# Input quantisation split into three stages over the steps of a tile, with its own scratch and in-place bitcast intermediates in the grid rounding

A Trainium2 kernel in raw Bass, reviewed for correctness before it was run.

## The reference

~~~python
import numpy as np
import jax
import jax.numpy as jnp
def _softmax(x, axis=-1):
    return jax.nn.softmax(x, axis=axis)
def _gelu(x):
    return jax.nn.gelu(x, approximate=True)
def _silu(x):
    return jax.nn.silu(x)
def _sigmoid(x):
    return jax.nn.sigmoid(x)
def _layernorm(x, axis=-1, eps=1e-05):
    m = jnp.mean(x, axis=axis, keepdims=True)
    v = jnp.var(x, axis=axis, keepdims=True)
    return (x - m) / jnp.sqrt(v + eps)
def _scatter_add(tgt, idx, src, axis=0):
    return tgt.at[idx].add(src)
def _segment_sum(src, seg, n):
    return jax.ops.segment_sum(src, seg, n)
kernel_name = 'mk_flamingo_gated_d1_seqx_r8_eac5cc'
def setup_inputs(seed: int=0):
    np.random.seed(seed)
    _w = jnp.asarray
    def _rec_inputs():
        import jax
        import jax.numpy as jnp
        _rk = jax.random.key(seed)
        x = -4.161e-06 + 1 * jax.random.normal(jax.random.fold_in(_rk, 1), (16, 64, 256), jnp.float32)
        _lenS = 64 - jax.random.randint(jax.random.fold_in(_rk, 7), (16,), 0, max(1, 64 // 4) + 1, jnp.int32)
        _lenS2 = 64 - jax.random.randint(jax.random.fold_in(_rk, 8), (16,), 0, max(1, 64 // 4) + 1, jnp.int32)
        _ctx_2048P = jax.random.normal(jax.random.fold_in(_rk, 11), (16, 16, 256), jnp.float32)
        _ctx_2048c = jax.random.dirichlet(jax.random.fold_in(_rk, 511), 0.3 * jnp.ones((16,), jnp.float32), (16, 64))
        _ctx_2048t = jnp.einsum('bsk,bkd->bsd', _ctx_2048c, _ctx_2048P)
        _ctx_2048t = _ctx_2048t * jax.lax.rsqrt(jnp.mean(jnp.square(_ctx_2048t)) + 1e-12) * 0.953939
        ctx_2048 = -0.000192764 + 0.999654 * (_ctx_2048t + 0.3 * jax.random.normal(jax.random.fold_in(_rk, 611), (16, 64, 256), jnp.float32))
        _g = jax.random.normal(jax.random.fold_in(_rk, 9001), (2, 1), jnp.float32)
        _g = jnp.sign(_g) * jnp.maximum(jnp.abs(_g), 1.0) + (_g == 0) * 1.0
        g_xattn = _g[0]
        g_ffn = _g[1]
        return (x, ctx_2048, g_xattn, g_ffn)
    x, ctx_2048, g_xattn, g_ffn = _rec_inputs()
    def _L0_xattn_setup():
        import jax, jax.numpy as jnp
        import numpy as np
        FP8_MAX = 448.0
        EPS = 1e-05
        def _fp8_roundtrip(x):
            return x.astype(jnp.float8_e4m3fn).astype(jnp.float32)
        def _div_clamp_fp8(x, scale):
            y = jnp.clip(x.astype(jnp.float32) / scale, -FP8_MAX, FP8_MAX)
            y = y.astype(jnp.bfloat16).astype(jnp.float32)
            return _fp8_roundtrip(y)
        def _ln(x, w, b):
            mu = jnp.mean(x, axis=-1, keepdims=True)
            var = jnp.mean(jnp.square(x - mu), axis=-1, keepdims=True)
            return (x - mu) * jax.lax.rsqrt(var + EPS) * w + b
        def _fp8_linear_pertensor(x, wq, w_scale, in_scale):
            xq = _div_clamp_fp8(x, in_scale)
            return jnp.einsum('bsi,oi->bso', xq * in_scale, wq) * w_scale
        def _gqa(q, k, v):
            scale = 1.0 / np.sqrt(q.shape[-1])
            scores = jnp.einsum('bsghd,btgd->bghst', q, k) * scale
            p = jax.nn.softmax(scores, axis=-1)
            return jnp.einsum('bghst,btgd->bsghd', p, v)
        key = jax.random.key(seed)
        ks = jax.random.split(key, 8)
        B, S, SC, H, NH, G, D = (2, 256, 64, 256, 16, 8, 128)
        def qw(k, out_f, in_f):
            w = jax.random.normal(k, (out_f, in_f), jnp.float32) * 0.02
            sc = jnp.max(jnp.abs(w)) / FP8_MAX
            return (_fp8_roundtrip(w / sc), sc.astype(jnp.float32))
        wq, wq_s = qw(ks[0], NH * D, H)
        wqx, wqx_s = qw(ks[1], NH * D, H)
        wk, wk_s = qw(ks[2], G * D, H)
        wv, wv_s = qw(ks[3], G * D, H)
        wproj, wp_s = qw(ks[4], H, 2 * NH * D)
        return {'hidden_states': jax.random.normal(ks[5], (B, S, H), jnp.float32), 'cond': jax.random.normal(ks[6], (B, SC, H), jnp.float32), 'ln_w': jnp.ones((H,), jnp.float32), 'ln_b': jnp.zeros((H,), jnp.float32), 'wq': wq, 'wq_scale': wq_s, 'q_in_scale': jnp.full((H,), 0.05, jnp.float32), 'wqx': wqx, 'wqx_scale': wqx_s, 'qx_in_scale': jnp.full((H,), 0.05, jnp.float32), 'wk': wk, 'wk_scale': wk_s, 'k_in_scale': jnp.full((H,), 0.05, jnp.float32), 'wv': wv, 'wv_scale': wv_s, 'v_in_scale': jnp.full((H,), 0.05, jnp.float32), 'w_kv_x': jax.random.normal(ks[7], (2 * G * D, H), jnp.float32) * 0.02, 'qln_w': jnp.ones((D,), jnp.float32), 'qln_b': jnp.zeros((D,), jnp.float32), 'kln_w': jnp.ones((D,), jnp.float32), 'kln_b': jnp.zeros((D,), jnp.float32), 'qxln_w': jnp.ones((D,), jnp.float32), 'qxln_b': jnp.zeros((D,), jnp.float32), 'kxln_w': jnp.ones((D,), jnp.float32), 'kxln_b': jnp.zeros((D,), jnp.float32), 'wproj': wproj, 'proj_w_scale': wp_s, 'proj_in_scale': jnp.asarray(0.05, jnp.float32), 'proj_smooth': jnp.full((2 * NH * D,), 0.05, jnp.float32)}
    _L0_xattn_all = _L0_xattn_setup()
    _L0_xattn_in = {k: v for k, v in _L0_xattn_all.items() if k in ('ln_w', 'ln_b', 'wq', 'wq_scale', 'q_in_scale', 'wqx', 'wqx_scale', 'qx_in_scale', 'wk', 'wk_scale', 'k_in_scale', 'wv', 'wv_scale', 'v_in_scale', 'w_kv_x', 'qln_w', 'qln_b', 'kln_w', 'kln_b', 'qxln_w', 'qxln_b', 'kxln_w', 'kxln_b', 'wproj', 'proj_w_scale', 'proj_in_scale', 'proj_smooth')}
    del _L0_xattn_all
    def _L0_ffn_setup():
        import jax, jax.numpy as jnp
        import numpy as np
        DIM = 256
        EXPERT_DIM = 128
        N_EXPERTS = 16
        TOPK = 2
        N_SHARED = 1
        B, T = (4, 256)
        key = jax.random.key(seed)
        ks = jax.random.split(key, 9)
        s = 0.02
        return {'x': jax.random.normal(ks[0], (B, T, DIM), jnp.float32), 'router_w': jax.random.normal(ks[1], (N_EXPERTS, DIM), jnp.float32) * s, 'router_bias': jnp.zeros((N_EXPERTS,), jnp.float32), 'Wu': jax.random.normal(ks[2], (N_EXPERTS, DIM, EXPERT_DIM), jnp.float32) * s, 'Wg': jax.random.normal(ks[3], (N_EXPERTS, DIM, EXPERT_DIM), jnp.float32) * s, 'Wd': jax.random.normal(ks[4], (N_EXPERTS, EXPERT_DIM, DIM), jnp.float32) * s, 'Su': jax.random.normal(ks[5], (N_SHARED, DIM, EXPERT_DIM * TOPK), jnp.float32) * s, 'Sg': jax.random.normal(ks[6], (N_SHARED, DIM, EXPERT_DIM * TOPK), jnp.float32) * s, 'Sd': jax.random.normal(ks[7], (N_SHARED, EXPERT_DIM * TOPK, DIM), jnp.float32) * s}
    _L0_ffn_all = _L0_ffn_setup()
    _L0_ffn_in = {k: v for k, v in _L0_ffn_all.items() if k in ('router_w', 'router_bias', 'Wu', 'Wg', 'Wd', 'Su', 'Sg', 'Sd')}
    del _L0_ffn_all
    return {'x': x, 'ctx_2048': ctx_2048, 'g_xattn': g_xattn, 'g_ffn': g_ffn, 'L0_xattn_ln_w': _L0_xattn_in['ln_w'], 'L0_xattn_ln_b': _L0_xattn_in['ln_b'], 'L0_xattn_wq': _L0_xattn_in['wq'], 'L0_xattn_wq_scale': _L0_xattn_in['wq_scale'], 'L0_xattn_q_in_scale': _L0_xattn_in['q_in_scale'], 'L0_xattn_wqx': _L0_xattn_in['wqx'], 'L0_xattn_wqx_scale': _L0_xattn_in['wqx_scale'], 'L0_xattn_qx_in_scale': _L0_xattn_in['qx_in_scale'], 'L0_xattn_wk': _L0_xattn_in['wk'], 'L0_xattn_wk_scale': _L0_xattn_in['wk_scale'], 'L0_xattn_k_in_scale': _L0_xattn_in['k_in_scale'], 'L0_xattn_wv': _L0_xattn_in['wv'], 'L0_xattn_wv_scale': _L0_xattn_in['wv_scale'], 'L0_xattn_v_in_scale': _L0_xattn_in['v_in_scale'], 'L0_xattn_w_kv_x': _L0_xattn_in['w_kv_x'], 'L0_xattn_qln_w': _L0_xattn_in['qln_w'], 'L0_xattn_qln_b': _L0_xattn_in['qln_b'], 'L0_xattn_kln_w': _L0_xattn_in['kln_w'], 'L0_xattn_kln_b': _L0_xattn_in['kln_b'], 'L0_xattn_qxln_w': _L0_xattn_in['qxln_w'], 'L0_xattn_qxln_b': _L0_xattn_in['qxln_b'], 'L0_xattn_kxln_w': _L0_xattn_in['kxln_w'], 'L0_xattn_kxln_b': _L0_xattn_in['kxln_b'], 'L0_xattn_wproj': _L0_xattn_in['wproj'], 'L0_xattn_proj_w_scale': _L0_xattn_in['proj_w_scale'], 'L0_xattn_proj_in_scale': _L0_xattn_in['proj_in_scale'], 'L0_xattn_proj_smooth': _L0_xattn_in['proj_smooth'], 'L0_ffn_router_w': _L0_ffn_in['router_w'], 'L0_ffn_router_bias': _L0_ffn_in['router_bias'], 'L0_ffn_Wu': _L0_ffn_in['Wu'], 'L0_ffn_Wg': _L0_ffn_in['Wg'], 'L0_ffn_Wd': _L0_ffn_in['Wd'], 'L0_ffn_Su': _L0_ffn_in['Su'], 'L0_ffn_Sg': _L0_ffn_in['Sg'], 'L0_ffn_Sd': _L0_ffn_in['Sd']}
def reference(x, ctx_2048, g_xattn, g_ffn, L0_xattn_ln_w, L0_xattn_ln_b, L0_xattn_wq, L0_xattn_wq_scale, L0_xattn_q_in_scale, L0_xattn_wqx, L0_xattn_wqx_scale, L0_xattn_qx_in_scale, L0_xattn_wk, L0_xattn_wk_scale, L0_xattn_k_in_scale, L0_xattn_wv, L0_xattn_wv_scale, L0_xattn_v_in_scale, L0_xattn_w_kv_x, L0_xattn_qln_w, L0_xattn_qln_b, L0_xattn_kln_w, L0_xattn_kln_b, L0_xattn_qxln_w, L0_xattn_qxln_b, L0_xattn_kxln_w, L0_xattn_kxln_b, L0_xattn_wproj, L0_xattn_proj_w_scale, L0_xattn_proj_in_scale, L0_xattn_proj_smooth, L0_ffn_router_w, L0_ffn_router_bias, L0_ffn_Wu, L0_ffn_Wg, L0_ffn_Wd, L0_ffn_Su, L0_ffn_Sg, L0_ffn_Sd):
    import jax
    import jax.numpy as jnp
    def _L0_xattn_ref(hidden_states, cond, ln_w, ln_b, wq, wq_scale, q_in_scale, wqx, wqx_scale, qx_in_scale, wk, wk_scale, k_in_scale, wv, wv_scale, v_in_scale, w_kv_x, qln_w, qln_b, kln_w, kln_b, qxln_w, qxln_b, kxln_w, kxln_b, wproj, proj_w_scale, proj_in_scale, proj_smooth):
        import jax, jax.numpy as jnp
        import numpy as np
        FP8_MAX = 448.0
        EPS = 1e-05
        def _fp8_roundtrip(x):
            return x.astype(jnp.float8_e4m3fn).astype(jnp.float32)
        def _div_clamp_fp8(x, scale):
            y = jnp.clip(x.astype(jnp.float32) / scale, -FP8_MAX, FP8_MAX)
            y = y.astype(jnp.bfloat16).astype(jnp.float32)
            return _fp8_roundtrip(y)
        def _ln(x, w, b):
            mu = jnp.mean(x, axis=-1, keepdims=True)
            var = jnp.mean(jnp.square(x - mu), axis=-1, keepdims=True)
            return (x - mu) * jax.lax.rsqrt(var + EPS) * w + b
        def _fp8_linear_pertensor(x, wq, w_scale, in_scale):
            xq = _div_clamp_fp8(x, in_scale)
            return jnp.einsum('bsi,oi->bso', xq * in_scale, wq) * w_scale
        def _gqa(q, k, v):
            scale = 1.0 / np.sqrt(q.shape[-1])
            scores = jnp.einsum('bsghd,btgd->bghst', q, k) * scale
            p = jax.nn.softmax(scores, axis=-1)
            return jnp.einsum('bghst,btgd->bsghd', p, v)
        b, s, _ = hidden_states.shape
        sc = cond.shape[1]
        d = qln_w.shape[0]
        nh = wq.shape[0] // d
        g = wk.shape[0] // d
        hpg = nh // g
        ln_out = _ln(hidden_states, ln_w, ln_b)
        q = _fp8_linear_pertensor(ln_out, wq, wq_scale, q_in_scale).reshape(b, s, g, hpg, d)
        q = _ln(q, qln_w, qln_b)
        k = _fp8_linear_pertensor(ln_out, wk, wk_scale, k_in_scale).reshape(b, s, g, d)
        k = _ln(k, kln_w, kln_b)
        v = _fp8_linear_pertensor(ln_out, wv, wv_scale, v_in_scale).reshape(b, s, g, d)
        core = _gqa(q, k, v).reshape(b, s, nh * d)
        qx = _fp8_linear_pertensor(ln_out, wqx, wqx_scale, qx_in_scale).reshape(b, s, g, hpg, d)
        qx = _ln(qx, qxln_w, qxln_b)
        kvx = jnp.einsum('bsi,oi->bso', cond, w_kv_x)
        kx, vx = jnp.split(kvx, 2, axis=-1)
        kx = _ln(kx.reshape(b, sc, g, d), kxln_w, kxln_b)
        vx = vx.reshape(b, sc, g, d)
        xout = _gqa(qx, kx, vx).reshape(b, s, nh * d)
        cat = jnp.concatenate([core, xout], axis=-1)
        catq = _div_clamp_fp8(cat, proj_smooth)
        return jnp.einsum('bsi,oi->bso', catq, wproj) * (proj_in_scale * proj_w_scale)
    def _L0_ffn_ref(x, router_w, router_bias, Wu, Wg, Wd, Su, Sg, Sd):
        import jax, jax.numpy as jnp
        import numpy as np
        DIM = 256
        EXPERT_DIM = 128
        N_EXPERTS = 16
        TOPK = 2
        N_SHARED = 1
        B, T = (4, 256)
        Bx, Tx, D = x.shape
        flat = x.reshape(Bx * Tx, D)
        logits = flat @ router_w.T
        scores = jax.nn.softmax(logits, axis=-1)
        _, topk_idx = jax.lax.top_k(logits + router_bias, TOPK)
        topk_scores = jnp.take_along_axis(scores, topk_idx, axis=-1)
        topk_scores = topk_scores / topk_scores.sum(-1, keepdims=True)
        combine = jnp.einsum('nk,nke->ne', topk_scores, jax.nn.one_hot(topk_idx, N_EXPERTS, dtype=scores.dtype))
        out = jnp.zeros_like(flat)
        for e in range(N_EXPERTS):
            h = jax.nn.silu(flat @ Wu[e]) * (flat @ Wg[e])
            out = out + combine[:, e:e + 1] * (h @ Wd[e])
        for s in range(N_SHARED):
            out = out + jax.nn.silu(flat @ Su[s]) * (flat @ Sg[s]) @ Sd[s]
        return out.reshape(Bx, Tx, D)
    x = x + jnp.tanh(g_xattn[0]) * _L0_xattn_ref(_layernorm(x, axis=-1), ctx_2048, L0_xattn_ln_w, L0_xattn_ln_b, L0_xattn_wq, L0_xattn_wq_scale, L0_xattn_q_in_scale, L0_xattn_wqx, L0_xattn_wqx_scale, L0_xattn_qx_in_scale, L0_xattn_wk, L0_xattn_wk_scale, L0_xattn_k_in_scale, L0_xattn_wv, L0_xattn_wv_scale, L0_xattn_v_in_scale, L0_xattn_w_kv_x, L0_xattn_qln_w, L0_xattn_qln_b, L0_xattn_kln_w, L0_xattn_kln_b, L0_xattn_qxln_w, L0_xattn_qxln_b, L0_xattn_kxln_w, L0_xattn_kxln_b, L0_xattn_wproj, L0_xattn_proj_w_scale, L0_xattn_proj_in_scale, L0_xattn_proj_smooth)
    x = x + jnp.tanh(g_ffn[0]) * _L0_ffn_ref(_layernorm(x, axis=-1), L0_ffn_router_w, L0_ffn_router_bias, L0_ffn_Wu, L0_ffn_Wg, L0_ffn_Wd, L0_ffn_Su, L0_ffn_Sg, L0_ffn_Sd)
    return x
_drawn_inputs = setup_inputs
def setup_inputs(seed=0):
    import zlib
    import numpy as np
    out = dict(_drawn_inputs(seed))
    spreads = {'L0_xattn_ln_w': (1.0, 0.6),
     'L0_xattn_ln_b': (0.0, 0.319),
     'L0_xattn_q_in_scale': (0.05000000074505806, 0.6),
     'L0_xattn_qx_in_scale': (0.05000000074505806, 0.6),
     'L0_xattn_k_in_scale': (0.05000000074505806, 0.6),
     'L0_xattn_v_in_scale': (0.05000000074505806, 0.6),
     'L0_xattn_qln_w': (1.0, 0.6),
     'L0_xattn_qln_b': (0.0, 0.8),
     'L0_xattn_kln_w': (1.0, 0.6),
     'L0_xattn_kln_b': (0.0, 0.8),
     'L0_xattn_qxln_w': (1.0, 0.6),
     'L0_xattn_qxln_b': (0.0, 0.8),
     'L0_xattn_kxln_w': (1.0, 0.6),
     'L0_xattn_kxln_b': (0.0, 0.8),
     'L0_xattn_proj_smooth': (0.05000000074505806, 0.559),
     'L0_ffn_router_bias': (0.0, 0.8)}
    factors = {'L0_ffn_router_w': 7.644,
     'L0_ffn_Wu': 7.144,
     'L0_ffn_Wg': 7.051,
     'L0_ffn_Wd': 7.026,
     'L0_ffn_Su': 3.617,
     'L0_ffn_Sg': 3.564,
     'L0_ffn_Sd': 3.567}
    for name, (base, spread) in spreads.items():
        noise = np.random.default_rng([zlib.crc32(name.encode()), seed]).standard_normal(out[name].shape)
        drawn = base * np.exp(spread * noise) if base else spread * noise
        out[name] = jnp.asarray(drawn.astype(out[name].dtype))
    for name, factor in factors.items():
        out[name] = (out[name] * factor).astype(out[name].dtype)
    return out
~~~

## The kernel before

This version passed the check below.

Parts that the change does not touch are left out, as marked.

~~~python
from contextlib import ExitStack
import numpy as np
import concourse.bass as bass
from concourse import mybir
F32 = mybir.dt.float32
F16 = mybir.dt.float16
BF16 = mybir.dt.bfloat16
U16 = mybir.dt.uint16
U32 = mybir.dt.uint32
ALU = mybir.AluOpType
ACT = mybir.ActivationFunctionType
AX = mybir.AxisListType
P = 128
NB, S, H = 16, 64, 256
TOK = NB * S
NT = TOK // P
HC = H // P
D = 128
NH, G = 16, 8
NE, TOPK, FE = 16, 2, 128
NSH = 2
NX = NE + NSH
EPS = 1e-5
FP8_MAX = 448.0
SCORE_SCALE = 1.0 / float(np.sqrt(D))
WKV_SCALE = 64.0
WF_SCALE = 16.0
NROW = 3 * NE + 1
COL = {}
# ... lines 30 to 36 left out
NCOL = _n
BANKS = [("k", 0), ("q", 0), ("q", 1), ("v", 0),
# ... lines 39 to 41 left out
XORDER = ("k", "q", "v", "qx")
FOLDS = [(kind, b, c) for group in (BANKS[0:4], BANKS[4:8], BANKS[8:12], BANKS[12:16])
         for kind, b in group for c in range(2)]
NFOLD = len(FOLDS) // 4
ON_PE = [0]
for _kind, _b, _c in FOLDS:
    ON_PE.append(ON_PE[-1] + (_kind != "vx"))
def ge(eng, sem, value):
    if isinstance(value, int) and value <= 0:
        return
    eng.wait_ge(sem, value)
def live(n, back):
    return not isinstance(n, int) or 0 <= n - back < 4 * NT
def run_steps(eng, step, between={}):
# ... lines 56 to 60 left out
    for n in range(4 * (NT - 1), 4 * NT + 4):
        between.get(n, lambda: None)()
        step(n // 4, n % 4)
def build(nc, x, cols, rowc, ident, cen, sel, ctxT, wkvN, wqN, wkN, wvN, wqxN, wpT, rwT, wffn, out):
    ctx = ExitStack()
    with ctx:
        def sb(name, shape, dt):
            return ctx.enter_context(nc.sbuf_tensor(name, shape, dt))
        def bank(name):
            return ctx.enter_context(nc.psum_tensor(name, [P, 512], F32))
        def sem(name):
            return ctx.enter_context(nc.semaphore(name))
        NU = 4
        NHT = NT // 2
        XW = 4 * HC * P
# ... lines 76 to 83 left out
        colv = sb("colv", [P, NCOL], F32)
        rowv = sb("rowv", [P, 2 * NE], F32)
        idf = sb("idf", [P, P], F32)
        cenf = sb("cenf", [P, P], F32)
        cenb = sb("cenb", [P, P], BF16)
        idb0 = sb("idb0", [P, P], BF16)
        arena = sb("arena", [P, 32768], F16)
        xq = arena[:, 0:NT * XW]
        NW = {"k": G * D, "q": NH * D, "v": G * D, "qx": NH * D}
        whi, wlo, o = {}, {}, NT * XW
        for part in (whi, wlo):
            for kind in XORDER:
                part[kind] = arena[:, o:o + HC * NW[kind]].rearrange("p (c o) -> p c o", c=HC)
                o += HC * NW[kind]
        ctxh = sb("ctxh", [P, HC, TOK], F16)
        ctxl = sb("ctxl", [P, HC, TOK], F16)
        wkvh = sb("wkvh", [P, HC, 2 * G * D], F16)
        wkvl = sb("wkvl", [P, HC, 2 * G * D], F16)
        XHf = arena[:, 0:8192]
        XLf = arena[:, 8192:16384]
        wp = sb("wp_sb", [P, 2 * NH, H], BF16)
        rot = sb("rot", [P, 6, 512], F32)
        raw = [[rot[:, 3 * i + b, :] for b in range(3)] for i in range(2)]
        xn = rot[:, 0:4, :].rearrange("p a b -> p (a b)")
        xT = sb("xT", [P, HC, TOK], F32)
        xin = sb("xin", [P, XW], BF16)
        xpr = sb("xpr", [P, XW], F32)
        xn2 = [xpr[:, :], rot[:, 3:5, :].rearrange("p a b -> p (a b)")]
        qT = sb("qT", [P, 2, 8, P], F32)
        kT = sb("kT", [P, 2, 4, P], F32)
        vf = sb("vf", [P, 2, 512], F32)
        vh = sb("vh", [P, NU, 512], F16)
        vl16 = sb("vl16", [P, NU, 512], F16)
        wkv_stage = sb("wkv_stage", [P, 4096], F32)
        reg1 = sb("reg1", [P, 2048], F32)
        reg2 = sb("reg2", [P, 2048], F32)
        prob = [reg1[:, 512 * i:512 * i + 512] for i in range(2)]
        probn = [reg1[:, 1024 + 512 * i:1536 + 512 * i] for i in range(2)]
        ctx_st = reg2[:, :]
        probT = [reg2[:, 512 * i:512 * i + 512].bitcast(F16) for i in range(2)]
        catq = [reg2[:, 1024 + 512 * i:1536 + 512 * i].bitcast(BF16) for i in range(2)]
        wkv_st = wkv_stage[:, :]
        wpf = wp[:, :, :].rearrange("p h o -> p (h o)")
        wraw = {"q": wpf[:, 0:4096], "qx": wpf[:, 4096:8192],
                "k": kT[:, :, :, :].rearrange("p a h t -> p (a h t)").bitcast(BF16),
                "v": qT[:, 0, :, :].rearrange("p h t -> p (h t)").bitcast(BF16)}
        wraw = {k: a.rearrange("p (h i) -> p h i", i=H) for k, a in wraw.items()}
        wraw["kx"] = wkv_stage[:, 0:2048].rearrange("p (h i) -> p h i", i=H)
        vx_st = wkv_stage[:, 2048:4096].rearrange("p (c o) -> p c o", c=HC)
        yv = sb("yv", [P, 1024], BF16)
        ya = sb("ya", [P, 1024], BF16)
        ym = sb("ym", [P, 1024], F16)
        ys = sb("ys", [P, 1024], F16)
        mx = sb("mx", [P, 8], F32)
        sm = sb("sm", [P, 8], F32)
        rinv = sb("rinv", [P, 2, 8], F32)
        NLH = 12
        st = sb("st", [P, NLH, 6], F32)
        vw = sb("vw", [P, 3, NLH], F32)
        va = sb("va", [P, NLH], F32)
        vl = sb("vl", [P, NLH], F32)
        r0 = sb("r0", [P, NLH], F32)
        nw = sb("nw", [P, 2, NLH], F32)
        cw = sb("cw", [P, NLH], F32)
        sinv = sb("sinv", [P, 4 * HC], F32)
        smi = sb("smi", [P, 2 * NH], F32)
        epsc = sb("epsc", [P, 2, NLH], F32)
        lnW = sb("lnW", [P, 2, NLH], F32)
        lnI = sb("lnI", [P, 2, NLH], F32)
        newt = sb("newt", [P, 2, NLH], F32)
        th = sb("th", [P, 2], F32)
        gate = sb("gate", [P, 3], F32)
        tst = sb("tst", [P, NT, 6], F32)
        tmv = sb("tmv", [P, NT, 2], F32)
        tw = sb("tw", [P, 8, NT], F32)
        tn = sb("tn", [P, 2, NT], F32)
        NS = 4
        zh = XHf[:, 0:2048].rearrange("p (c t) -> p c t", c=HC)
        zl = XHf[:, 2048:4096].rearrange("p (c t) -> p c t", c=HC)
        zT = XLf[:, 0:4096].bitcast(F32).rearrange("p (c t) -> p c t", c=HC)
        WE = 3 * H
        wst = [XLf[:, 4096 + 2 * WE * i:4096 + 2 * WE * (i + 1)].bitcast(F32) for i in range(2)]
        weh, wel = [[a[:, :, :].rearrange("p c o -> p (c o)")[:, WE * i:WE * (i + 1)] for i in range(NS)]
                    for a in (wkvh, wkvl)]
        hs = [wkv_stage[:, 512 * i:512 + 512 * i] for i in range(2)]
        ht = [wkv_stage[:, 1024 + 512 * i:1536 + 512 * i] for i in range(2)]
        hf = [XHf[:, 4096 + 1024 * i:5120 + 1024 * i].bitcast(F32) for i in range(2)]
        hh = [XHf[:, 6144 + 512 * i:6656 + 512 * i] for i in range(NS)]
        hl = [reg1[:, 256 * i:256 * i + 256].bitcast(F16) for i in range(NS)]
        yo = [wkv_stage[:, 2048 + 256 * i:2304 + 256 * i] for i in range(NT)]
        tail = arena[:, 16384:20480].bitcast(F32)
        sel_sb = tail[0:NROW, 0:NX * P // 2].bitcast(BF16).rearrange("p (e m) -> p e m", e=NX)
        combT = tail[0:NROW, 1152:1664].bitcast(BF16)
        idb = tail[:, 1664:1728].bitcast(BF16)
        rws = tail[:, 1728:1760].rearrange("p (c e) -> p c e", c=HC)
        NTE = NT * NE
        ctxhf, ctxlf = [a[:, :, :].rearrange("p c t -> p (c t)").bitcast(F32) for a in (ctxh, ctxl)]
        rt = [ctxhf[:, NTE * i:NTE * (i + 1)].rearrange("p (t e) -> p t e", t=NT) for i in range(8)]
        m8 = ctxlf[:, 0:64].rearrange("p (t k) -> p t k", t=NT)
        i8 = ctxlf[:, 64:128].bitcast(U32).rearrange("p (t k) -> p t k", t=NT)
        i8f = ctxlf[:, 128:192].rearrange("p (t k) -> p t k", t=NT)
        rs8 = ctxlf[:, 192:216].rearrange("p (a t) -> p a t", a=3)
        cbt = ctxlf[:, 256:256 + NT * 32].bitcast(BF16).rearrange("p (t e) -> p t e", t=NT)
        def fold_bank(j):
# ... lines 188 to 220 left out
        xin_done = sem("xin_done")
        xclip_done = sem("xclip_done")
        xabs_done = sem("xabs_done")
        xmag_done = sem("xmag_done")
        xbig_done = sem("xbig_done")
        xgrid_done = sem("xgrid_done")
        ctx_hi = sem("ctx_hi")
        ctx_ready = sem("ctx_ready")
# ... lines 229 to 293 left out
        def _(sp):
# ... lines 295 to 304 left out
            def load(e, n, par):
                ge(sp, we_lo, n - 1)
                ge(sp, we_hi, n - 1)
                sp.dma_start(wst[par], wffn[bass.ds(e, 1), :, :].rearrange("a p n -> p (a n)")
                             if not isinstance(e, int) else wffn[e, :, :]).then_inc(we_ld[par], 16)
            load(0, 0, 0)
# ... lines 311 to 322 left out
        def _(gp):
# ... lines 324 to 328 left out
            def inputs_over_scale(T):
                gp.wait_ge(xT_evac, 4)
                ge(gp, xgrid_done, T)
                gp.tensor_tensor(xin[:, :].rearrange("p (j c t) -> p j c t", j=4, c=HC),
                                 xT[:, :, bass.ds(T * P, P)].unsqueeze(1).to_broadcast([P, 4, HC, P]),
                                 sinv[:, :].rearrange("p (j c) -> p j c", j=4).unsqueeze(3)
                                 .to_broadcast([P, 4, HC, P]), ALU.mult).then_inc(xin_done, 1)
            def context_low():
                gp.wait_ge(ctx_hi, 1)
                gp.tensor_tensor(ctxl[:, :, :].rearrange("p c t -> p (c t)"), ctx_st,
                                 ctxh[:, :, :].rearrange("p c t -> p (c t)"), ALU.subtract)\
                  .then_inc(ctx_ready, 1)
            gp.wait_ge(prep_done, 1)
# ... lines 342 to 344 left out
            def variance(n, x):
                gp.wait_ge(bn_done, n + 1)
                ge(gp, coef_done, n)
                gp.tensor_tensor(vw[:, 0, :], st[:, :, 2], st[:, :, 5], ALU.add)
                chained(achain, gp.tensor_tensor(vw[:, 1, :], st[:, :, 1], st[:, :, 1], ALU.mult), 3 * n + 1)
                gp.tensor_tensor(vw[:, 0, :], vw[:, 0, :], epsc[:, x, :], ALU.add)
                chained(achain, gp.tensor_scalar(vw[:, 2, :], vw[:, 1, :], float(D), None, ALU.mult), 3 * n + 2)
                gp.tensor_tensor(va[:, :], vw[:, 2, :], vw[:, 0, :], ALU.add).then_inc(var_done, 1)
                gp.wait_ge(var_done, n + 1)
                gp.tensor_tensor(vw[:, 1, :], va[:, :], newt[:, 0, :], ALU.mult).then_inc(achain, 1)
            def coefficients(n):
# ... lines 356 to 358 left out
                chained(nchain, gp.tensor_tensor(nw[:, 1, :], nw[:, 0, :], r0[:, :], ALU.mult), 3 * n + 2)
                chained(nchain, gp.tensor_tensor(nw[:, 0, :], nw[:, 1, :], newt[:, 1, :], ALU.add), 3 * n + 3)
                ge(gp, norm0_done, n)
                ge(gp, norm1_done, n)
# ... lines 363 to 369 left out
            def values_low(t, c):
                n = NU * t + c
                gp.wait_ge(v_hi, n + 1)
                gp.tensor_tensor(vl16[:, c, :], vf[:, c % 2, :], vh[:, c, :], ALU.subtract).then_inc(v_lo, 1)
            def normalise(w, s):
                gp.wait_ge(rinv_done, w + 1)
# ... lines 376 to 380 left out
            def step(t, c):
                n = NU * t + c
                proj, attend = live(n, 0), live(n, 2)
                if attend:
                    normalise(n - 2, c % 2)
                if proj:
                    variance(n, c // 2)
                    coefficients(n)
                    norm_bank(n, c, 1)
                    norm_bank(n, c, 2)
                    values_low(t, c)
                if c == 0 and live(n, -NU):
                    inputs_over_scale(t + 1)
                if isinstance(n, int) and n == 0:
                    context_low()
                if isinstance(n, int) and n == 2:
                    load_output_weights()
            def load_tail():
# ... lines 399 to 402 left out
            def low(n, j):
                gp.wait_ge(hid_hi, n + 1)
                ge(gp, down_done, n - 3)
                gp.tensor_tensor(hl[j % 4], hf[j % 2], hh[j % 4], ALU.subtract).then_inc(hid_lo, 1)
            for n in range(4):
                low(n, n)
# ... lines 409 to 412 left out
        def _(act):
# ... lines 414 to 472 left out
            def heads_out(n, c, i):
                kind, b = BANKS[4 * c + i]
                act.wait_ge(headT_done, 3 * n + i + 1)
                ge(act, score_done, n - 1)
                if isinstance(n, int) and n == 0 and i == 0:
                    act.wait_ge(fold_done, 2 * NFOLD)
                if kind in ("q", "qx"):
# ... lines 480 to 491 left out
            def step(t, c):
                n, before = NU * t + c, (c - 1) % NU
                proj, heads, attend = live(n, 0), live(n, 1), live(n, 2)
                if proj:
                    evacuate(n, c, 0)
                if heads:
                    norm_bank0(n - 1, before)
                if proj:
                    evacuate(n, c, 1)
                if attend:
                    expo(n - 2, c % 2)
                if proj:
                    evacuate(n, c, 2)
                if heads:
                    heads_out(n - 1, before, 0)
                if proj:
                    values_high(t, c)
                if heads:
# ... lines 510 to 512 left out
                if heads:
                    heads_out(n - 1, before, 2)
                if proj:
                    roots(n)
                if isinstance(n, int) and n < 3:
                    for j in range(NFOLD * (n + 1), NFOLD * (n + 2)):
                        fold_high(j)
# ... lines 520 to 555 left out
            for n in range(8):
                expert(n, n % 4)
                between.get(n, lambda: None)()
            with act.Fori(2, NX // 2 - 1) as i:
                for j in range(4):
# ... lines 561 to 564 left out
        def _(pe):
# ... lines 566 to 588 left out
            def project(t, c, i):
# ... lines 590 to 595 left out
                ps = proj_ps[i % 2][:, :]
                first = isinstance(t, int) and t == 0
                if first:
                    pe.wait_ge(fold_lo, FOLDS.index((kind, b, 1)) + 1)
                k = 0
                if kind in ("kx", "vx"):
# ... lines 602 to 604 left out
                    for a, w in ((ctxh, wkvh), (ctxh, wkvl), (ctxl, wkvh)):
                        for ch in range(HC):
                            lhs = a[:, ch, bass.ds(t * P, P)]
                            mm = pe.matmul(ps, lhs, w[:, ch, o:o + 512], start=(k == 0), stop=(k == 5))
                            k += 1
                else:
                    j = XORDER.index(kind)
                    pe.wait_ge(xgrid_done, t + 1)
                    for ch in range(HC):
                        lhs = xq[:, bass.ds(t * XW + (j * HC + ch) * P, P)]
                        for w in (whi, wlo):
                            mm = pe.matmul(ps, lhs, w[kind][:, ch, 512 * b:512 * b + 512],
# ... lines 617 to 644 left out
            def values(w, u):
                pe.wait_ge(prob_lo, w + 1)
                pe.wait_ge(v_lo, w + 1)
                if isinstance(w, int) and w == 0:
                    pe.wait_ge(fold_lo, 4 * NFOLD)
                ge(pe, y_done, w)
# ... lines 651 to 661 left out
            def output(w, u, tile):
# ... lines 663 to 665 left out
                for h in range(8):
                    mm = pe.matmul(out_ps[:, 0:H], catq[u % 2][:, h * P:(h + 1) * P], wp[:, 8 * u + h, :],
                                   start=(u == 0 and h == 0), stop=(u == NU - 1 and h == 7))
                mm.then_inc(op_done, 1)
            def z_transposes(half, c):
                pe.wait_ge(xn_done, 3 + half)
                if half == 0 and c == 0:
                    pe.wait_ge(proj_evac, 3 * NU * NT)
                    pe.wait_ge(v_full, NU * NT)
                if half == 1 and c == 0:
                    pe.wait_ge(res_done, NT)
                if half == 1:
# ... lines 678 to 692 left out
            def step(t, c):
                n, before = NU * t + c, (c - 1) % NU
                proj, heads, attend = live(n, 0), live(n, 1), live(n, 2)
                if proj:
                    project(t, c, 0)
                if attend:
                    scores(n - 2, c % 2)
                if isinstance(n, int) and n == NU * NT + 1:
                    router(0)
                if proj:
                    project(t, c, 1)
                if live(n, 3):
                    values(n - 3, (c - 3) % NU)
                if live(n, 4) and proj:
                    output(n - 4, c, t - 1)
                if proj:
                    project(t, c, 2)
                if heads:
                    head_transposes(n - 1, before, 0)
                if live(n, 4) and not proj:
                    output(n - 4, c, t - 1)
                if proj:
                    project(t, c, 3)
                if heads:
# ... lines 717 to 719 left out
                if heads:
                    head_transposes(n - 1, before, 2)
                if isinstance(n, int) and n < 3:
                    for j in range(NFOLD * (n + 1), NFOLD * (n + 2)):
                        fold(j)
                if isinstance(n, int) and n == NU - 1:
                    pe.wait_ge(ld_wp, 16)
            for j in range(2, NFOLD):
# ... lines 728 to 754 left out
            def combine(n, e, half):
                ge(pe, hid_done, n)
                pe.matmul(comb_ps[:, :], sel_sb[:, e, :] if isinstance(e, int)
                          else sel_sb[:, bass.ds(e, 1), :].rearrange("p a m -> p (a m)"),
                          combT[:, half * 512:half * 512 + 512], start=True, stop=True).then_inc(comb_rows, 1)
            def down(n, j, first, last):
                pe.wait_ge(hid_lo, n + 1)
                for i in range(4):
                    ps = pv_ps[i // 2][:, (i % 2) * H:(i % 2) * H + H]
                    ti = slice(i * P, i * P + P)
                    for k, (a, w) in enumerate(((hh, weh), (hl, weh), (hh, wel))):
                        mm = pe.matmul(ps, a[j][:, ti], w[j][:, 2 * H:3 * H],
                                       start=(first and i % 2 == 0 and k == 0), stop=(last and k == 2),
                                       skip_group_check=True)
                mm.then_inc(down_done, 1)
# ... lines 770 to 782 left out
            for n in range(8):
                between.get(n, lambda: None)()
                expert(n, n % 4)
            with pe.Fori(2, 4) as i:
# ... lines 787 to 804 left out
        def _(ve):
# ... lines 806 to 810 left out
            def newton(r, v, a, b):
                link(ve.tensor_tensor(a, v, r, ALU.mult))
                link(ve.tensor_tensor(b, a, r, ALU.mult))
                link(ve.tensor_scalar(a, b, -0.5, 1.5, ALU.mult, ALU.add))
                link(ve.tensor_tensor(r, r, a, ALU.mult))
            def row_stats(t0, t1, loads=None):
                for t in range(t0, t1):
                    if loads and t % NHT == 0:
                        ve.wait_ge(loads[t // NHT], 16)
                    ins = ve.bn_stats(tst[:, t, :], xs[:, t * H:(t + 1) * H])
                link(ins)
                for t in range(t0, t1):
                    ins = ve.bn_aggr(tmv[:, t, :], tst[:, t, :])
                link(ins)
            ve.wait_ge(ld_cols, 16)
            a0, b0 = COL["in_k"][0], COL["in_qx"][1]
            ve.reciprocal(sinv[:, :], colv[:, a0:b0])
            a0, b0 = COL["smooth"]
            ve.reciprocal(smi[:, :], colv[:, a0:b0])
            for x, h0, h1, scale in ((0, 0, 4, "s_k"), (0, 4, NLH, "s_q"), (1, 4, NLH, "s_qx")):
                ve.tensor_copy(lnW[:, x, h0:h1], col(scale).to_broadcast([P, h1 - h0]))
            link(ve.memset(lnW[:, 1, 0:4], 1.0 / WKV_SCALE))
            ve.memset(newt[:, 0, :], -0.5)
            ve.memset(newt[:, 1, :], 1.5)
            link(ve.reciprocal(lnI[:, :, :], lnW[:, :, :]))
            link(ve.tensor_tensor(lnI[:, :, :], lnI[:, :, :], lnI[:, :, :], ALU.mult))
            ve.tensor_scalar(epsc[:, :, :], lnI[:, :, :], D * EPS, None, ALU.mult)
            a0, b0 = COL["qw"][0], COL["kxw"][1]
            ve.tensor_scalar(colv[:, a0:b0], colv[:, a0:b0], float(np.sqrt(D)), None, ALU.mult).then_inc(prep_done, 1)
            ve.wait_ge(tanh_done, 1)
            ve.tensor_scalar(gate[:, 0:1], th[:, 0:1], col("s_proj"), None, ALU.mult)
            link(ve.tensor_scalar(gate[:, 1:2], th[:, 1:2], 1.0 / WF_SCALE, None, ALU.mult))
            link(ve.tensor_scalar(gate[:, 2:3], gate[:, 0:1], col("s_pin"), None, ALU.mult))
            row_stats(0, NT, ld_x)
            var, mean = tmv[:, :, 1], tmv[:, :, 0]
            ve.tensor_scalar(tw[:, 0, :], var, EPS, None, ALU.add).then_inc(ln_in, 1)
            ve.wait_ge(ln_root, 1)
            newton(tw[:, 2, :], tw[:, 0, :], tw[:, 4, :], tw[:, 5, :])
            link(ve.tensor_copy(tn[:, 0, :], tw[:, 2, :]))
            link(ve.tensor_tensor(tw[:, 4, :], tn[:, 0, :], tn[:, 0, :], ALU.mult))
            link(ve.tensor_tensor(tw[:, 5, :], tw[:, 4, :], var, ALU.mult))
            ve.tensor_scalar(tw[:, 0, :], tw[:, 5, :], EPS, None, ALU.add).then_inc(ln_in, 1)
            ve.wait_ge(ln_root, 2)
            newton(tw[:, 2, :], tw[:, 0, :], tw[:, 4, :], tw[:, 5, :])
            link(ve.tensor_tensor(tn[:, 0, :], tn[:, 0, :], tw[:, 2, :], ALU.mult))
            link(ve.scalar_tensor_tensor(tn[:, 1, :], mean, -1.0, tn[:, 0, :], ALU.mult, ALU.mult))
            for t in range(NT):
                ins = ve.tensor_scalar(xn[:, t * H:(t + 1) * H], xs[:, t * H:(t + 1) * H],
                                       tn[:, 0, t:t + 1], tn[:, 1, t:t + 1], ALU.mult, ALU.add)
                if t % NHT == NHT - 1:
                    ins.then_inc(xn_done, 1)
            def fold_low(j):
                ve.wait_ge(fold_hi, j + 1)
                src, scale, (high, low) = fold_source(j)
                ve.scalar_tensor_tensor(low, src, scale, high, ALU.mult, ALU.subtract).then_inc(fold_lo, 1)
            for j in range(2):
                fold_low(j)
            def to_grid(y, q, sems, n, wait_free=None):
                clip, absolute, mag, big, grid = sems
                ve.tensor_scalar(y, y, FP8_MAX, -FP8_MAX, ALU.min, ALU.max).then_inc(clip, 1)
                ve.wait_ge(clip, n + 1)
                ve.tensor_scalar(ya[:, :].bitcast(U16), y.bitcast(U16), 0x7FFF, None,
                                 ALU.bitwise_and).then_inc(absolute, 1)
                ve.wait_ge(absolute, n + 1)
                ve.tensor_scalar(ym[:, :], ya[:, :], 128.0, 3.0, ALU.mult, ALU.max).then_inc(mag, 1)
                ve.wait_ge(mag, n + 1)
                ve.tensor_tensor(ys[:, :], y, ym[:, :], ALU.add).then_inc(big, 1)
                ve.wait_ge(big, n + 1)
                if wait_free:
                    wait_free()
                ve.tensor_tensor(q, ys[:, :], ym[:, :], ALU.subtract).then_inc(grid, 1)
            def inputs_to_grid(T):
                ve.wait_ge(xin_done, T + 1)
                to_grid(xin[:, :], xq[:, bass.ds(T * XW, XW)], (xclip_done, xabs_done, xmag_done, xbig_done, xgrid_done), T)
            in3 = xin[:, :].rearrange("p (j c t) -> p j c t", j=4, c=HC)
            ve.wait_ge(xT_evac, HC)
            ve.tensor_tensor(in3, xT[:, :, 0:P].unsqueeze(1).to_broadcast([P, 4, HC, P]),
                             sinv[:, :].rearrange("p (j c) -> p j c", j=4).unsqueeze(3)
                             .to_broadcast([P, 4, HC, P]), ALU.mult).then_inc(xin_done, 1)
            inputs_to_grid(0)
            for j in range(2, NFOLD):
                fold_low(j)
            def stats(n, c, i):
                ve.wait_ge(proj_evac, 3 * n + i + 1)
                for h in range(4):
                    ins = ve.bn_stats(st[:, 4 * i + h, :], raw[c % 2][i][:, h * D:(h + 1) * D])
                if i == 2:
                    ins.then_inc(bn_done, 1)
            def prob_low(w, s):
                ve.wait_ge(prob_hi, w + 1)
                ve.tensor_tensor(probT[s][:, 512:1024], probT_ps[:, :], probT[s][:, 0:512],
                                 ALU.subtract).then_inc(prob_lo, 1)
            def softmax_in(w, s):
                s3 = score_ps[:, :].rearrange("p (g t) -> p g t", t=S)
                ve.wait_ge(score_done, w + 1)
                ve.tensor_reduce(mx[:, :], s3, AX.X, ALU.max).then_inc(max_done, 1)
                ve.wait_ge(max_done, w + 1)
                ge(ve, probn_done, w - 1)
                ve.tensor_tensor(prob[s].rearrange("p (g t) -> p g t", t=S), s3,
                                 mx[:, :].unsqueeze(2).to_broadcast([P, 8, S]),
                                 ALU.subtract).then_inc(sub_done, 1)
            def softmax_sum(w, s):
                ve.wait_ge(exp_done, w + 1)
                ve.tensor_reduce(sm[:, :], prob[s].rearrange("p (g t) -> p g t", t=S), AX.X,
                                 ALU.add).then_inc(sum_done, 1)
                ve.wait_ge(sum_done, w + 1)
                ve.reciprocal(rinv[:, s, :], sm[:, :]).then_inc(rinv_done, 1)
            def over_smooth(w, u):
                ve.wait_ge(pv_done, w + 1)
                y3 = yv[:, :].rearrange("p (h t) -> p h t", t=P)
                for b in range(2):
                    ins = ve.tensor_tensor(y3[:, :, b * S:(b + 1) * S],
                                           pv_ps[b][:, :].rearrange("p (h t) -> p h t", t=S),
                                           smi[:, 8 * u:8 * u + 8].unsqueeze(2).to_broadcast([P, 8, S]),
                                           ALU.mult)
                ins.then_inc(y_done, 1)
            def quantise(w, u):
                ve.wait_ge(y_done, w + 1)
                to_grid(yv[:, :], catq[u % 2], (clip_done, abs_done, mag_done, big_done, catq_done), w,
                        lambda: ge(ve, op_done, w - 1))
            def residual(t):
                ve.wait_ge(op_done, NU * (t + 1))
                xt = xs[:, bass.ds(t * H, H)]
                ve.scalar_tensor_tensor(xt, out_ps[:, 0:H], gate[:, 2:3], xt, ALU.mult, ALU.add)\
                  .then_inc(res_done, 1)
            def step(t, c):
                n, before = NU * t + c, (c - 1) % NU
                proj, heads, attend = live(n, 0), live(n, 1), live(n, 2)
                if live(n, 3):
                    prob_low(n - 3, (c - 3) % 2)
                if proj:
                    stats(n, c, 0)
                if attend:
                    softmax_in(n - 2, c % 2)
                if proj:
                    stats(n, c, 1)
                if attend:
                    softmax_sum(n - 2, c % 2)
                if proj:
                    stats(n, c, 2)
                if live(n, 3):
                    over_smooth(n - 3, (c - 3) % NU)
                if live(n, 3):
                    quantise(n - 3, (c - 3) % NU)
                if proj and c == 1 and live(n, -NU):
                    inputs_to_grid(t + 1)
                if c == 3 and live(n, NU):
                    residual(t - 1)
                if isinstance(n, int) and n == 0:
                    ve.wait_ge(ld_ctx, 16)
                    ve.tensor_copy(ctxh[:, :, :].rearrange("p c t -> p (c t)"), ctx_st).then_inc(ctx_hi, 1)
                if isinstance(n, int) and n < 3:
                    for j in range(NFOLD * (n + 1), NFOLD * (n + 2)):
                        fold_low(j)
            def rows_in(half):
                r = slice(NHT * half, NHT * half + NHT)
                ve.wait_ge(res_done, NHT * (half + 1))
                row_stats(r.start, r.stop)
                ve.tensor_scalar(tw[:, 0, r], var[:, r], EPS, None, ALU.add).then_inc(ln_in, 1)
            def rows_scale(half):
                r = slice(NHT * half, NHT * half + NHT)
                ve.wait_ge(ln_root, 3 + half)
                newton(tw[:, 2, r], tw[:, 0, r], tw[:, 4, r], tw[:, 5, r])
                link(ve.scalar_tensor_tensor(tn[:, 1, r], mean[:, r], -1.0, tw[:, 2, r], ALU.mult, ALU.mult))
            def rows_out(half):
                for j in range(NHT):
                    t = NHT * half + j
                    ins = ve.tensor_scalar(xn2[half][:, j * H:(j + 1) * H], xs[:, t * H:(t + 1) * H],
                                           tw[:, 2, t:t + 1], tn[:, 1, t:t + 1], ALU.mult, ALU.add)
                ins.then_inc(xn_done, 1)
            def z_low(half, c):
                sl = slice(half * 512, half * 512 + 512)
                ve.wait_ge(z_evac, HC * half + c + 1)
                ve.tensor_tensor(zl[:, c, sl], zT[:, c, sl], zh[:, c, sl], ALU.subtract).then_inc(zl_done, 1)
            def z_low0(half):
                z_low(half, 0)
            def z_low1(half):
                z_low(half, 1)
            iota = rowv[:, NE:2 * NE].unsqueeze(1).to_broadcast([P, NHT, NE])
            def over_experts(a):
                return a.unsqueeze(2).to_broadcast([P, NHT, NE])
            def route_top(half):
                r = slice(NHT * half, NHT * half + NHT)
                logits, biased, ex = [a[:, r, :] for a in rt[:3]]
                ve.wait_ge(logit_done, half + 1)
                link(ve.tensor_copy(logits, logit_ps[half][:, 0:NHT * NE].rearrange("p (t e) -> p t e", t=NHT)))
                ve.tensor_tensor(biased, logits, rowv[:, 0:NE].unsqueeze(1).to_broadcast([P, NHT, NE]), ALU.add)
                link(ve.tensor_reduce(rs8[:, 0, r], logits, AX.X, ALU.max))
                ve.tensor_tensor(ex, logits, over_experts(rs8[:, 0, r]), ALU.subtract).then_inc(rexp_in, 1)
                for t in range(r.start, r.stop):
                    ins = ve.max(m8[:, t, :], rt[1][:, t, :])
                link(ins)
            def route_mask(half):
                r = slice(NHT * half, NHT * half + NHT)
                m1, m2 = rt[3][:, r, :], rt[4][:, r, :]
                for t in range(r.start, r.stop):
# ... lines 1007 to 1010 left out
                link(ve.tensor_tensor(m2, iota, i8f[:, r, 1:2].to_broadcast([P, NHT, NE]), ALU.is_equal))
                link(ve.tensor_tensor(m1, m1, m2, ALU.add))
            def route_weights(half):
                r = slice(NHT * half, NHT * half + NHT)
# ... lines 1015 to 1017 left out
                link(ve.tensor_tensor(m2, ex, m1, ALU.mult))
                link(ve.tensor_reduce(rs8[:, 1, r], m2, AX.X, ALU.add))
                link(ve.reciprocal(rs8[:, 2, r], rs8[:, 1, r]))
                link(ve.tensor_tensor(comb, m2, over_experts(rs8[:, 2, r]), ALU.mult))
                link(ve.tensor_copy(c16[:, :, 0:NE], comb))
                link(ve.tensor_tensor(rem, comb, c16[:, :, 0:NE], ALU.subtract))
                link(ve.tensor_copy(c16[:, :, NE:2 * NE], rem))
                link(ve.tensor_tensor(rem2, rem, c16[:, :, NE:2 * NE], ALU.subtract))
                link(ve.tensor_copy(c16[:, :, 2 * NE:3 * NE], rem2))
                ve.memset(c16[:, :, 3 * NE:4 * NE], 1.0).then_inc(comb_done, 1)
# ... lines 1028 to 1037 left out
            def split_lo(n, j):
                ve.wait_ge(we_hi, n + 1)
                ve.scalar_tensor_tensor(wel[j], wst[j % 2], WF_SCALE, weh[j], ALU.mult,
                                        ALU.subtract).then_inc(we_lo, 1)
            def first_low(n):
                return lambda half: split_lo(n, n)
# ... lines 1044 to 1062 left out
            def results(half):
                ve.wait_ge(down_done, NX * (half + 1))
                for j in range(4):
                    t = 4 * half + j
                    ve.scalar_tensor_tensor(yo[t], pv_ps[j // 2][:, (j % 2) * H:(j % 2) * H + H],
                                            gate[:, 1:2], xs[:, t * H:(t + 1) * H], ALU.mult,
                                            ALU.add).then_inc(y_ready, 1)
            def expert(n, j, ahead=True):
                hidden(n, j)
# ... lines 1072 to 1075 left out
            for n in range(8):
                expert(n, n % 4)
                between.get(n, lambda: None)()
            with ve.Fori(2, 4) as i:
                for j in range(4):
# ... lines 1081 to 1092 left out
def kernel(**inputs):
# ... lines 1094 to 1106 left out
    cols = np.concatenate(
# ... lines 1108 to 1110 left out
        + [everywhere(a) for a in (at["wq_scale"], at["wk_scale"], at["wqx_scale"], at["wv_scale"],
                                   at["proj_w_scale"], at["proj_in_scale"], v["g_xattn"], v["g_ffn"])], axis=1)
    rowc = np.concatenate([np.broadcast_to(ff["router_bias"][None, :], (P, NE)),
                           np.broadcast_to(np.arange(NE, dtype=np.float32)[None, :], (P, NE))], axis=1)
    sel = np.zeros((NROW, NX, P), np.float32)
    for e in range(NX):
# ... lines 1117 to 1133 left out
    for name, a in arrays.items():
        a = np.ascontiguousarray(a)
        feed["in_" + name] = a
        args.append(nc.dram_tensor("in_" + name, a.shape, mybir.dt.from_np(a.dtype), kind="ExternalInput").ap())
    args.append(nc.dram_tensor("out_y", (TOK, H), F32, kind="ExternalOutput").ap())
# ... lines 1139 to 1142 left out
~~~

## The change

The fp8-grid rounding of the next tile's scaled inputs ran as one burst of five dependent Vector instructions at `c == 1`. It is now cut into `inputs_magnitude`, `inputs_raise` and `inputs_round`, issued at `c` = 1, 2 and 3, so that the waits between dependent instructions are covered by other Vector work. The input path gets its own magnitude buffer `xm` and keeps the raised sum in `xin` itself through an F16 view. `ya` disappears because the absolute value is now formed in the bytes of `ym`, so SBUF use stays the same.

~~~diff
--- before.py
+++ after.py
@@ -130,11 +130,11 @@
         wraw = {k: a.rearrange("p (h i) -> p h i", i=H) for k, a in wraw.items()}
         wraw["kx"] = wkv_stage[:, 0:2048].rearrange("p (h i) -> p h i", i=H)
         vx_st = wkv_stage[:, 2048:4096].rearrange("p (c o) -> p c o", c=HC)
         yv = sb("yv", [P, 1024], BF16)
-        ya = sb("ya", [P, 1024], BF16)
         ym = sb("ym", [P, 1024], F16)
         ys = sb("ys", [P, 1024], F16)
+        xm = sb("xm", [P, XW], F16)
         mx = sb("mx", [P, 8], F32)
         sm = sb("sm", [P, 8], F32)
         rinv = sb("rinv", [P, 2, 8], F32)
         NLH = 12
@@ -868,27 +868,41 @@
             def to_grid(y, q, sems, n, wait_free=None):
                 clip, absolute, mag, big, grid = sems
                 ve.tensor_scalar(y, y, FP8_MAX, -FP8_MAX, ALU.min, ALU.max).then_inc(clip, 1)
                 ve.wait_ge(clip, n + 1)
-                ve.tensor_scalar(ya[:, :].bitcast(U16), y.bitcast(U16), 0x7FFF, None,
+                ve.tensor_scalar(ym[:, :].bitcast(U16), y.bitcast(U16), 0x7FFF, None,
                                  ALU.bitwise_and).then_inc(absolute, 1)
                 ve.wait_ge(absolute, n + 1)
-                ve.tensor_scalar(ym[:, :], ya[:, :], 128.0, 3.0, ALU.mult, ALU.max).then_inc(mag, 1)
+                ve.tensor_scalar(ym[:, :], ym[:, :].bitcast(BF16), 128.0, 3.0, ALU.mult, ALU.max).then_inc(mag, 1)
                 ve.wait_ge(mag, n + 1)
                 ve.tensor_tensor(ys[:, :], y, ym[:, :], ALU.add).then_inc(big, 1)
                 ve.wait_ge(big, n + 1)
                 if wait_free:
                     wait_free()
                 ve.tensor_tensor(q, ys[:, :], ym[:, :], ALU.subtract).then_inc(grid, 1)
-            def inputs_to_grid(T):
+            xin16 = xin[:, :].bitcast(F16)
+            def inputs_magnitude(T):
                 ve.wait_ge(xin_done, T + 1)
-                to_grid(xin[:, :], xq[:, bass.ds(T * XW, XW)], (xclip_done, xabs_done, xmag_done, xbig_done, xgrid_done), T)
+                ve.tensor_scalar(xin[:, :], xin[:, :], FP8_MAX, -FP8_MAX, ALU.min, ALU.max).then_inc(xclip_done, 1)
+                ve.wait_ge(xclip_done, T + 1)
+                ve.tensor_scalar(xm[:, :].bitcast(U16), xin[:, :].bitcast(U16), 0x7FFF, None,
+                                 ALU.bitwise_and).then_inc(xabs_done, 1)
+                ve.wait_ge(xabs_done, T + 1)
+                ve.tensor_scalar(xm[:, :], xm[:, :].bitcast(BF16), 128.0, 3.0, ALU.mult, ALU.max).then_inc(xmag_done, 1)
+            def inputs_raise(T):
+                ve.wait_ge(xmag_done, T + 1)
+                ve.tensor_tensor(xin16, xin[:, :], xm[:, :], ALU.add).then_inc(xbig_done, 1)
+            def inputs_round(T):
+                ve.wait_ge(xbig_done, T + 1)
+                ve.tensor_tensor(xq[:, bass.ds(T * XW, XW)], xin16, xm[:, :], ALU.subtract).then_inc(xgrid_done, 1)
             in3 = xin[:, :].rearrange("p (j c t) -> p j c t", j=4, c=HC)
             ve.wait_ge(xT_evac, HC)
             ve.tensor_tensor(in3, xT[:, :, 0:P].unsqueeze(1).to_broadcast([P, 4, HC, P]),
                              sinv[:, :].rearrange("p (j c) -> p j c", j=4).unsqueeze(3)
                              .to_broadcast([P, 4, HC, P]), ALU.mult).then_inc(xin_done, 1)
-            inputs_to_grid(0)
+            inputs_magnitude(0)
+            inputs_raise(0)
+            inputs_round(0)
             for j in range(2, NFOLD):
                 fold_low(j)
             def stats(n, c, i):
                 ve.wait_ge(proj_evac, 3 * n + i + 1)
@@ -951,10 +965,10 @@
                 if live(n, 3):
                     over_smooth(n - 3, (c - 3) % NU)
                 if live(n, 3):
                     quantise(n - 3, (c - 3) % NU)
-                if proj and c == 1 and live(n, -NU):
-                    inputs_to_grid(t + 1)
+                if proj and c > 0 and live(n, -NU):
+                    (inputs_magnitude, inputs_raise, inputs_round)[c - 1](t + 1)
                 if c == 3 and live(n, NU):
                     residual(t - 1)
                 if isinstance(n, int) and n == 0:
                     ve.wait_ge(ld_ctx, 16)
~~~

## The check

The check is the build for the chip, then a run in the instruction-level simulator with its race detector on. The run must end, and the outputs must be finite and agree with the reference within bounds. The ways it can end:

A. it passes
B. a data race: two accesses to the same memory (SBUF, PSUM or DRAM) that nothing orders, a PSUM bank conflict among them
C. a semaphore race: a wait that different increments can meet, or an increment or clear that is not ordered with a wait and can change what the wait sees
D. deadlock or hang: instructions wait on each other for ever, whether the build finds the cycle, the simulator stops, or the run times out
E. NaN or inf turns up in an output or on the way
F. wrong values: finite, but they differ from the reference by more than the check allows
G. a read of memory that was never written or still holds another tile's data, or an access out of bounds
H. the build refuses the kernel: no space, an operand or instruction that the hardware rules do not allow, or a check of the builder such as low-precision accumulation
I. the chip stops the program with an error

## The review, before the run

**Space.** `ya` was [128, 1024] BF16, 2048 bytes per partition. `xm` is [128, XW] F16 with XW = 4·2·128 = 1024, also 2048 bytes. The total is unchanged.

**Ownership of `xin`.**
- GpSimd writes `xin` for tile T in `inputs_over_scale(T)`, after `ge(gp, xgrid_done, T)`.
- The last reader of tile T-1 is now `inputs_round(T-1)`, through `xin16`, and that instruction increments `xgrid_done`. Its T-th increment is exactly what GpSimd waits for.
- The in-place raise happens before the round, so it is covered too.
- Tile 0 is written by Vector in the prologue, and GpSimd's T = 1 write waits for count 1.

**Chain inside the input path.**
- Clip to abs waits on `xclip_done`, and abs to magnitude waits on `xabs_done`.
- `inputs_raise` opens with `ve.wait_ge(xmag_done, T + 1)` and `inputs_round` with `ve.wait_ge(xbig_done, T + 1)`.
- Every read-after-write on the Vector engine therefore has a wait, even across steps. Each semaphore rises once per T and is waited at T+1.

**Reuse of `xm`.** `inputs_round(T)` reads it, and the abs instruction of T+1 writes it. Between them GpSimd waits for `xgrid_done` before it raises `xin_done`, on which `inputs_magnitude` waits. The quantise path no longer shares this scratch. That matters because `quantise` now runs between the three stages; a shared `ym` would have been overwritten.

**Reuse of `ym`.** The previous `quantise` reads it in the final subtract. It is now overwritten one instruction earlier, in the abs. That write still follows the wait on `clip` at n+1, and the clip was issued after that subtract on the same in-order engine. The passing version already relied on this kind of order for `ym`, between the input path's final subtract and the next `quantise`.

**In-place dtype changes.** `ym` and `xm` are read as BF16 and written as F16 at the same addresses. `xin` is read as BF16 and written as F16. All are 2-byte, unit step and exactly coincident, so no element is overwritten before it is read, even with both halves streamed. The bitwise instruction has U16 on both sides.

**Numerics.** The operand values and output dtypes are as before: the BF16 absolute value, an F16 magnitude of at most 448·128 = 57344, and an F16 sum of at most 57792, below 65504. The former `ys` was F16, and so is `xin16`.

**Trip counts.** The condition is `proj and c > 0 and live(n, -NU)`. For t = 0 to NT-2 each stage runs once with T = t+1. On the last tile `live(n, -NU)` is false. With the prologue that makes NT increments of `xgrid_done`. `c` is a Python integer, so the tuple index is 0 to 2.

**Deadlock, the place that deserves the least trust.** `xgrid_done` for t+1 now arrives at the end of Vector step 4t+3, behind `quantise`, while PE needs it at step 4t+4.
- At n = 3, `over_smooth(0)` waits for `values(0)`, which PE issues in step 3. That needs `prob_low(0)`, at the start of Vector step 3, and `fold_lo` = 32, reached at the end of Vector step 2.
- In general `quantise(n-3)` waits for `op_done` ≥ n-4, which is `output(n-5)` in PE step n-1.
- Vector step n needs PE, ScalarE and GpSimd work of steps up to n only.
- GpSimd's step 4(t+1) wait on `xgrid_done` comes last in that step and is not needed by Vector step 4t+3.
- `residual(t-1)` comes after the round and waits for `output` in the same PE step. No cycle appears.

**`xq`.** Each tile has its own columns, and PE still waits for `xgrid_done` ≥ t+1. The later increment only strengthens the order.

**Left-out lines.** A remaining use of `ya` or `inputs_to_grid` there would stop the build, but none of the visible code suggests one.

Chances: A 91%, B 3%, C 1%, D 2%, E 0.5%, F 1%, G 0.5%, H 1%, I 0%.

Forecast: A

## The result

The version passed the check. It also gave the right result on a Trainium2 chip.

## An earlier try

An earlier version of this change deadlocked:

~~~text
DeadlockException: Deadlock detected!
simulate(): machine quiescent with 35 timeline(s) still parked — deadlock:
  core 0 I-142: parked on SemWait { wait: SyncWait { sync_type: semaphore, id: 135, ant_name: Some("bn_done"), wait_mode: sem_ge_imm, wait_value: Some(1), wait_reg: None }, receive_overhead_ns: 35 }
  core 0 I-143: parked on DeviceAcquire { device: Engine { engine: Pool, component: WAIT_STAGE }, role: OTHER, parts: DeviceParts { mask: 65535, mode: 0 } }
  core 0 I-145: parked on DeviceAcquire { device: Engine { engine: Pool, component: WAIT_STAGE }, role: OTHER, parts: DeviceParts { mask: 65535, mode: 0 } }
  core 0 I-146: parked on DeviceAcquire { device: Engine { engine: Pool, component: WAIT_STAGE }, role: OTHER, parts: DeviceParts { mask: 65535, mode: 0 } }
  core 0 I-148: parked on DeviceAcquire { device: Engine { engine: Pool, component: WAIT_STAGE }, role: OTHER, parts: DeviceParts { mask: 65535, mode: 0 } }
  core 0 I-150: parked on DeviceAcquire { device: Engine { engine: Pool, component: WAIT_STAGE }, role: OTHER, parts: DeviceParts { mask: 65535, mode: 0 } }
[cut]
~~~

From that version to this one:

~~~diff
--- before.py
+++ after.py
@@ -888,21 +888,28 @@
                                  ALU.bitwise_and).then_inc(xabs_done, 1)
                 ve.wait_ge(xabs_done, T + 1)
                 ve.tensor_scalar(xm[:, :], xm[:, :].bitcast(BF16), 128.0, 3.0, ALU.mult, ALU.max).then_inc(xmag_done, 1)
             def inputs_raise(T):
                 ve.wait_ge(xmag_done, T + 1)
                 ve.tensor_tensor(xin16, xin[:, :], xm[:, :], ALU.add).then_inc(xbig_done, 1)
             def inputs_round(T):
                 ve.wait_ge(xbig_done, T + 1)
                 ve.tensor_tensor(xq[:, bass.ds(T * XW, XW)], xin16, xm[:, :], ALU.subtract).then_inc(xgrid_done, 1)
+            in3 = xin[:, :].rearrange("p (j c t) -> p j c t", j=4, c=HC)
+            ve.wait_ge(xT_evac, HC)
+            ve.tensor_tensor(in3, xT[:, :, 0:P].unsqueeze(1).to_broadcast([P, 4, HC, P]),
+                             sinv[:, :].rearrange("p (j c) -> p j c", j=4).unsqueeze(3)
+                             .to_broadcast([P, 4, HC, P]), ALU.mult).then_inc(xin_done, 1)
             inputs_magnitude(0)
             inputs_raise(0)
             inputs_round(0)
+            for j in range(2, NFOLD):
+                fold_low(j)
             def stats(n, c, i):
                 ve.wait_ge(proj_evac, 3 * n + i + 1)
                 for h in range(4):
                     ins = ve.bn_stats(st[:, 4 * i + h, :], raw[c % 2][i][:, h * D:(h + 1) * D])
                 if i == 2:
                     ins.then_inc(bn_done, 1)
             def prob_low(w, s):
                 ve.wait_ge(prob_hi, w + 1)
                 ve.tensor_tensor(probT[s][:, 512:1024], probT_ps[:, :], probT[s][:, 0:512],
~~~

## Why

**Tile 0 start-up, decided by the earlier try.** The diff between the two tries adds the Vector multiply that fills `xin` for tile 0, its `xT_evac` wait and `for j in range(2, NFOLD): fold_low(j)`.

Code order on Vector: `inputs_magnitude(0)` opens with `ve.wait_ge(xin_done, T + 1)`, so it needs 1. It stands before every `step`, and so before `stats(n, c, 2)`, which raises `bn_done`. Code order on GpSimd in step 0: `variance(0, 0)` opens with `gp.wait_ge(bn_done, n + 1)`, which is 1. `inputs_over_scale(1)`, the only other visible source of `xin_done`, comes later in that step.

Without the prologue multiply, Vector waits for GpSimd's `xin_done`, and GpSimd waits for Vector's `bn_done`. The message agrees: I-142 is parked on `bn_done` with value 1, and the instructions after it are held at the Pool engine's wait stage. The Vector line is not in the printed part, so that half rests on the code.

A second lock stood behind the first. `inputs_over_scale(1)` waits for `ge(gp, xgrid_done, T)`, which `inputs_round(0)` must raise. In this version Vector itself supplies the first `xin_done`, so both locks are open.

**Fold counts.** Two folds precede the input path, six follow it, and steps 0 to 2 add eight each: 2 + 6 + 24 = 32. This meets `pe.wait_ge(fold_lo, 4 * NFOLD)`. Restoring only the multiply would have left at most 26, so that wait could never pass. PE would have stopped sooner: before its step 0, `fold(4)` waits for `fold_lo` = 3, and Vector would add no fold beyond the first two before `stats(0, 0, 0)`, which needs PE's first project of step 0. Not run.

**Scratch kept apart.** At c = 2 and c = 3, `quantise` stands before the input stage, so it writes `ym` between `inputs_magnitude` and `inputs_raise`, and again before `inputs_round`. The input stages read `xm`, which `quantise` never touches. Keeping `ym` for both would have mixed the magnitudes of two tensors into finite wrong values. For tile 1 the first collision would have come at n = 3, where `quantise(0)` runs ahead of `inputs_round(1)`. Not run.

**`xin` used for two things.** `inputs_raise` overwrites it with the F16 sum, and `inputs_round` reads that sum and raises `xgrid_done`. GpSimd writes the next tile only after `ge(gp, xgrid_done, T)`. A guard on an earlier semaphore such as `xbig_done` would not by itself cover the subtract's read. Here that read would then be ordered only indirectly, through later waits such as the one on `bn_done`, which Vector raises after the subtract, in the `variance` that precedes `inputs_over_scale` in GpSimd's step. Not run.

**Waits across steps.** The second and third stages each open with the wait on the stage before: `xmag_done` at T + 1, then `xbig_done` at T + 1. Each semaphore rises once per tile, in the prologue for tile 0 and once for each later tile.

**In-place views.** Input and output cover exactly the same bytes with 2-byte elements and unit step. The Trainium skill's VectorE page reports wrong copies where source and destination are shifted against each other, which is not the case here.

**Later grid, no cycle.** `xgrid_done` for tile T now comes at Vector step 4T-1, behind `quantise(4T-4)`. That needs `values(4T-4)`, in PE step 4T-1, and outputs up to 4T-6, in PE step 4T-2. PE first waits on the new count in step 4T, later than both.

**Range.** The magnitude reaches at most 57344 and the sum 57792, both inside F16.

**Not settled.** No run isolates the missing multiply from the missing folds, and none tries a shared scratch or a dropped wait. The time gained by the split is not shown either.

## On a chip

This version also gave the right result on a Trainium2 chip, which covers that run. On a chip the order of dependent Vector instructions matters: the Trainium skill's VectorE page measures stale same-engine reads where no semaphore stands between writer and reader. Here the code has a wait at each such place in the new path.

## The review in hindsight

The forecast was right. The step that decided it is "Tile 0 is written by Vector in the prologue, and GpSimd's T = 1 write waits for count 1": that prologue write is one of the pieces the deadlocked try lacked. The review also named deadlock as the place deserving the least trust, and its general count holds: `quantise(n-3)` needs outputs only up to PE step n-1, so the later `xgrid_done` closes no cycle.

One real gap: the deadlock trace starts at n = 3. It says "`fold_lo` = 32, reached at the end of Vector step 2" without adding up 2 + 6 + 24, and it does not walk step 0, where GpSimd's `variance` precedes `inputs_over_scale(1)` and Vector's `inputs_magnitude(0)` precedes `stats`. The earlier try hung exactly there. The lines for that walk are printed, and in this version it comes out clean.

## What to carry to other kernels

When a burst of work is cut into stages, list every semaphore that the old prologue raised and check that the first trip still has its producer: here, without the prologue multiply, Vector waits before its step 0 and GpSimd inside its step 0, each for the other. Walk step 0 on each engine in code order, since a producer that sits behind a wait on its own consumer cannot start the chain. For each stage moved past other work, check that the scratch between stages is not written by what now runs between them, and that the buffer's release semaphore comes from its new last reader.
